# A change to a kernel

A Trainium2 kernel in raw Bass. Each change is traced through the code before it is run; then its result is given, and at the end why.

## The inputs

The reference program's inputs, by name, type and shape:

~~~text
L0_attn_x: float32 [2, 1024, 128]
L0_attn_w_qkv: float32 [384, 128]
L0_attn_w_out: float32 [128, 128]
L0_attn_b_out: float32 [128]
L0_ffn_Wg: float32 [128, 8]
L0_ffn_w1: float32 [128, 512]
L0_ffn_w2: float32 [512, 128]
L1_attn_in_proj_w: float32 [512, 128]
L1_attn_in_proj_b: float32 [512]
L1_attn_conv_w: float32 [256, 1, 4]
L1_attn_conv_b: float32 [256]
L1_attn_x_proj_w: float32 [40, 256]
L1_attn_dt_proj_w: float32 [256, 8]
L1_attn_dt_proj_b: float32 [256]
L1_attn_A_log: float32 [256, 16]
L1_attn_D_param: float32 [256]
L1_attn_out_proj_w: float32 [128, 256]
L1_attn_out_proj_b: float32 [128]
L1_ffn_w_up: float32 [512, 128]
L1_ffn_w_down: float32 [128, 512]
~~~

## The kernel

This version passes the check below. Parts that the changes do not touch are left out, as marked.

~~~python
from contextlib import ExitStack
import concourse.bass as bass
from concourse import mybir
F32 = mybir.dt.float32
BF16 = mybir.dt.bfloat16
ALU = mybir.AluOpType
ACT = mybir.ActivationFunctionType
AX = mybir.AxisListType
P = 128
CH = 512
TPC = CH // P
LN_EPS = 1e-5
RMS_EPS = 1e-8
F32_EPS = 1.1920928955078125e-07
MASKED = -1.0e30
FREE = 2
def macaron_kernel(nc, x_in, w_qkvT, w_outT, b_out, Wg, w1, w2, in_wT, in_b, conv_w, conv_b,
                   xp_wT, dt_wT, dt_b, A_log, D_param, op_wT, op_b, upT, downT, out):
    B, L, D = x_in.shape
    T = B * L
    NT = T // P
    NC = T // CH
    TPB = L // P
    E = Wg.shape[1]
    DFF = w1.shape[1]
    KB = DFF // P
    H, HD, WIN = 16, 8, 64
    JG = 4
    HPG = H // JG
    DI = in_wT.shape[1] // 2
    HV = DI // P
    DC = conv_w.shape[1]
    NS = A_log.shape[1]
    RK = dt_wT.shape[0]
# ... lines 35 to 37 left out
    with ExitStack() as ctx:
        def sb(name, shape, dt=F32):
            return ctx.enter_context(nc.sbuf_tensor(name, shape, dt))
        def sem(name):
            return ctx.enter_context(nc.semaphore(name))
# ... lines 43 to 64 left out
        identb = sb("identb", [P, P], BF16)
        ones = sb("ones", [P, P])
        mask = sb("mask", [P, NT, P], BF16)
        qmask = sb("qmask", [P, HPG])
# ... lines 69 to 97 left out
        qm = sb("qm", [P, HPG, P])
        kT = sb("kT", [P, P // 2 + P])
        ssub = sb("ssub", [P, JG, HPG * P])
        pT = sb("pT", [P, 2, HPG * P])
        smax = sb("smax", [P, H])
# ... lines 103 to 118 left out
        va = du[:, :, :].rearrange("p q (s h e) -> p q s h e", s=2, h=H)
# ... lines 120 to 124 left out
        bank = [ctx.enter_context(nc.psum_tensor(f"bank{i}", [P, 512], F32)) for i in range(4)]
        bk45 = ctx.enter_context(nc.psum_tensor("bk45", [P, 1024], F32))
        bk67 = ctx.enter_context(nc.psum_tensor("bk67", [P, 1024], F32))
        psT, psD = bk45[:, 0:512], bk45[:, 512:1024]
        psG, psQ = bk67[:, 0:512], bk67[:, 512:1024]
# ... lines 130 to 133 left out
        set_attn = sem("set_attn")
# ... lines 135 to 141 left out
        def layer_norm_semaphores(name, ternary=False):
            return {
                "stats": sem(name + "_stats"),
                "ln_step": sem(name + "_lnstep"),
                "nscale": sem(name + "_nscale") if ternary else None,
                "veps": sem(name + "_veps"),
                "rstd": sem(name + "_rstd"),
                "xn": sem(name + "_xn"),
                "xpose": sem(name + "_xpose"),
            }
        class Ffn:
            def __init__(self, name, ternary, w_up, w_down, func):
# ... lines 154 to 167 left out
                else:
                    self.logit = sem(name + "_logit")
                    self.topd = sem(name + "_topd")
                    self.tope = sem(name + "_tope")
                    self.scale = sem(name + "_scale")
        moe0 = Ffn("moe0", False, w1s, w2s, ACT.Relu)
        moe1 = Ffn("moe1", False, w1s, w2s, ACT.Relu)
        ter0 = Ffn("ter0", True, wup, wdn, ACT.Gelu)
        ter1 = Ffn("ter1", True, wup, wdn, ACT.Gelu)
        at = {k: sem("at_" + k) for k in (
            "xw", "xsh", "qkv", "qk", "v", "s", "max", "nmax", "exp",
            "rden", "p", "pt", "pts", "pvg", "pv", "cx", "op", "xupd", "ksh")} | layer_norm_semaphores("at")
        m1 = {k: sem("m1_" + k) for k in (
            "xT", "proj", "xb", "cstep", "conv", "u", "g")} | layer_norm_semaphores("m1")
# ... lines 182 to 188 left out
        def xs(tok0, n):
            return x[:, bass.ds(tok0, n)]
        carried = [0]
        def carry_wait_vector():
            carried[0] += 1
            nc.vector.tensor_copy(carrier[:, carried[0]:carried[0] + 1], half[:, 0:1])
        def stepper(eng, s, base):
            count = [0]
            def link(ins):
                count[0] += 1
                ins.then_inc(s, 1)
                eng.wait_ge(s, base + count[0])
            return link
        LN_DVE = {False: 1, True: 4}
        def ln_stats(dve, r, idx, tok0, nt, ternary):
            link = stepper(dve, r["ln_step"], idx * LN_DVE[ternary])
            for i in range(nt):
                last = nc.vector.bn_stats(stats[:, i, :], xs(tok0 + i * D, D))
            link(last)
            carry_wait_vector()
            for i in range(nt):
                last = nc.vector.bn_aggr(mv[:, i, :], stats[:, i, :])
            last.then_inc(r["stats"], 1)
        def ln_apply(dve, r, idx, tok0, nt, ternary):
            dve.wait_ge(r["rstd"], idx + 1)
            scale = powers[:, 0:nt]
            if ternary:
                link = stepper(dve, r["ln_step"], idx * LN_DVE[ternary] + 1)
                link(nc.vector.tensor_tensor(rr[:, 0:nt], powers[:, TPC:TPC + nt], powers[:, 0:nt], ALU.mult))
                carry_wait_vector()
                nc.vector.tensor_scalar(rr[:, 0:nt], rr[:, 0:nt], RMS_EPS, None, ALU.add).then_inc(r["ln_step"], 1)
                dve.wait_ge(r["ln_step"], idx * LN_DVE[ternary] + 3)
                nc.vector.reciprocal(sd[:, 0:nt], rr[:, 0:nt]).then_inc(r["ln_step"], 1)
                dve.wait_ge(r["ln_step"], idx * LN_DVE[ternary] + 4)
                scale = nscale[:, 0:nt]
                nc.vector.tensor_tensor(scale, powers[:, 0:nt], sd[:, 0:nt], ALU.mult).then_inc(r["nscale"], 1)
                dve.wait_ge(r["nscale"], idx + 1)
            if not isinstance(idx, int) or idx > 0:
                dve.wait_ge(r["xpose"], idx)
            for i in range(nt):
                last = nc.vector.tensor_scalar(xn[:, i * D:(i + 1) * D], xs(tok0 + i * D, D), mv[:, i, 0:1],
                                               scale[:, i:i + 1], ALU.subtract, ALU.mult)
            last.then_inc(r["xn"], 1)
        def ln_pool(pool, r, idx, nt, ternary):
            pool.wait_ge(r["stats"], idx + 1)
            last = nc.gpsimd.tensor_tensor(veps[:, 0:nt], mv[:, 0:nt, 1], lneps[:, 0:nt], ALU.add)
            n = nt
            if ternary:
                last = nc.gpsimd.tensor_tensor(veps[:, TPC:2 * TPC], mv[:, :, 1], zeros[:, 0:TPC], ALU.add)
                n = 2 * TPC
            last.then_inc(r["veps"], 1)
            pool.wait_ge(r["veps"], idx + 1)
            nc.gpsimd.tensor_tensor(powers[:, 0:n], veps[:, 0:n], lnpow[:, 0:n], ALU.pow).then_inc(r["rstd"], 1)
        def ffn_vector(dve, f, before, count):
            dve.wait_ge(before, count)
            def gate(c):
# ... lines 245 to 255 left out
                link(nc.vector.tensor_tensor(g12[:, :, :], tope[:, :, 0:2],
                                             gz[:, 1, :].rearrange("p (i o) -> p i o", o=1).to_broadcast([P, TPC, 2]),
                                             ALU.mult))
                link(nc.vector.tensor_tensor(gz[:, 2, :], g12[:, :, 0], g12[:, :, 1], ALU.add))
                link(nc.vector.tensor_scalar(gz[:, 3, :], gz[:, 2, :], F32_EPS, 2.0, ALU.max, ALU.mult))
                link(nc.vector.reciprocal(gz[:, 4, :], gz[:, 3, :]))
                link(nc.vector.tensor_tensor(gn[:, :, :], g12[:, :, :],
                                             gz[:, 4, :].rearrange("p (i o) -> p i o", o=1).to_broadcast([P, TPC, 2]),
                                             ALU.mult))
                nc.vector.tensor_tensor(gs[:, :], gn[:, :, 0], gn[:, :, 1], ALU.add).then_inc(f.scale, 1)
            def rms(c):
                link = stepper(dve, f.gstep, c * 2)
                dve.wait_ge(f.ssq, c + 1 + FREE)
                nc.vector.tensor_scalar(gz[:, 0, :], psG[:, 0:TPC], 1.0 / DFF, None, ALU.mult).then_inc(f.gsum, 1)
                dve.wait_ge(f.rms, c + 1)
                link(nc.vector.tensor_scalar(gz[:, 2, :], gz[:, 1, :], RMS_EPS, 2.0, ALU.add, ALU.mult))
                link(nc.vector.reciprocal(gs[:, :], gz[:, 2, :]))
            def update(c):
                dve.wait_ge(f.down, c + 1)
                if not f.ternary:
                    dve.wait_ge(f.scale, c + 1)
                for i in range(TPC):
                    at_ = c * CH + i * D
                    last = nc.vector.scalar_tensor_tensor(out=xs(at_, D), in0=psD[:, i * D:(i + 1) * D],
                                                          scalar=gs[:, i:i + 1], in1=xs(at_, D),
                                                          op0=ALU.mult, op1=ALU.add)
                last.then_inc(f.xupd, 1)
            side = rms if f.ternary else gate
            t_ = f.ternary
            ln_stats(dve, f.ln, 0, 0, TPC, t_)
# ... lines 286 to 296 left out
        def ffn_pool(pool, f):
            def squares(c):
                for k in range(KB):
                    pool.wait_ge(f.h, c * KB + k + 1)
                    if not isinstance(c, int) or c > 0:
                        pool.wait_ge(f.ssq, c + FREE)
                    nc.gpsimd.tensor_tensor(hsq[:, k, :], hT[:, k, :], hT[:, k, :], ALU.mult).then_inc(f.hsq, 1)
            def root(c):
                pool.wait_ge(f.gsum, c + 1)
                nc.gpsimd.tensor_tensor(gz[:, 1, :], gz[:, 0, :], half[:, 0:TPC], ALU.pow).then_inc(f.rms, 1)
# ... lines 307 to 318 left out
        def transposes(pe, xn_s, xpose_s, xT_s, idx):
            pe.wait_ge(xn_s, idx + 1)
            if not isinstance(idx, int) or idx > 0:
                pe.wait_ge(xT_s, idx)
            for i in range(TPC):
                last = nc.tensor.transpose(psT[:, i * P:(i + 1) * P], xn[:, i * P:(i + 1) * P], ident[:, :])
            last.then_inc(xpose_s, 1)
        def ffn_tensor(pe, f):
            def up(c):
                pe.wait_ge(f.xT, c + 1)
                if not f.ternary:
                    if not isinstance(c, int) or c > 0:
                        pe.wait_ge(f.topd, c + FREE)
                    for i in range(TPC):
                        last = nc.tensor.matmul(psG[:, i * 8:(i + 1) * 8], xT[:, i * P:(i + 1) * P], wg[:, :],
                                                start=True, stop=True)
                    last.then_inc(f.logit, 1)
                for k in range(KB):
                    nc.tensor.matmul(bank[k][:, :], f.w_up[:, k * P:(k + 1) * P], xT[:, :],
                                     start=True, stop=True).then_inc(f.up, 1)
            def down(c):
                if not isinstance(c, int) or c > 0:
                    pe.wait_ge(f.xupd, c + FREE)
                for k in range(KB):
                    pe.wait_ge(f.h, c * KB + k + 1)
                    for i in range(TPC):
                        last = nc.tensor.matmul(psD[:, i * P:(i + 1) * P], hT[:, k, i * P:(i + 1) * P],
                                                f.w_down[:, k, :], start=(k == 0 and i == 0), stop=(k == KB - 1),
                                                skip_group_check=True)
                last.then_inc(f.down, 1)
                if f.ternary:
                    for k in range(KB):
                        pe.wait_ge(f.hsq, c * KB + k + 1)
                        for i in range(TPC):
                            last = nc.tensor.matmul(psG[:, i:i + 1], hsq[:, k, i * P:(i + 1) * P], ones[:, 0:1],
                                                    start=(k == 0 and i == 0), stop=(k == KB - 1),
                                                    skip_group_check=True)
                    last.then_inc(f.ssq, 1)
            transposes(pe, f.xn, f.xpose, f.xT, 0)
            with pe.Fori(0, NC - 1) as c:
                up(c)
                transposes(pe, f.xn, f.xpose, f.xT, c + 1)
                down(c)
            up(NC - 1)
            down(NC - 1)
        def copy_xT(act, xpose_s, xT_s, used_s, used, idx):
            act.wait_ge(xpose_s, idx + 1)
            if not isinstance(idx, int) or idx > 0:
                act.wait_ge(used_s, used)
            nc.scalar.copy(xT[:, :], psT).then_inc(xT_s, 1)
        def ffn_scalar(act, f):
            def hidden(c):
                for k in range(KB):
                    act.wait_ge(f.up, c * KB + k + 1)
                    nc.scalar.activation(hT[:, k, :], bank[k][:, :], f.func).then_inc(f.h, 1)
            def gate(c):
                act.wait_ge(f.topd, c + 1 + FREE)
                nc.scalar.activation(tope[:, :, :], topd[:, :, :], ACT.Exp).then_inc(f.tope, 1)
            if f.ternary:
                nc.scalar.preload_act_table(f.func)
            copy_xT(act, f.xpose, f.xT, f.up, 0, 0)
            with act.Fori(0, NC - 1) as c:
                hidden(c)
                copy_xT(act, f.xpose, f.xT, f.up, (c + 1) * KB, c + 1)
                if not f.ternary:
                    gate(c)
            hidden(NC - 1)
            if not f.ternary:
                gate(NC - 1)
        def is_tile(t):
            return not isinstance(t, int) or 0 <= t < NT
        def after(t):
            return not isinstance(t, int) or t >= 0
        def over_tiles(eng, body):
            body(0, 0)
            body(1, 1)
            with eng.Fori(0, NT // 2 - 2) as pair:
                for q in range(2):
                    body(pair * 2 + 2 + q, q)
            for t in range(NT - 2, NT + 2):
                body(t, t % 2)
        scores_bank = [bank[0], bank[1], bank[2], bank[0]]
        def attn_vector(dve):
            dve.wait_ge(moe0.xupd, NC + FREE)
            psP = bank[3][:, P:2 * P]
            def context(t):
                dve.wait_ge(at["pv"], t + 1)
                nc.vector.tensor_copy(cxT[:, :], psD).then_inc(at["cx"], 1)
            def maxima(t, j):
                heads = slice(j * HPG, (j + 1) * HPG)
                dve.wait_ge(at["s"], t * JG + j + 1)
                nc.vector.tensor_reduce(smax[:, heads], scores_bank[j][:, :].rearrange("p (a k) -> p a k", a=HPG),
                                        AX.X, ALU.max).then_inc(at["max"], 1)
                dve.wait_ge(at["max"], t * JG + j + 1)
                nc.vector.tensor_scalar(nmax[:, heads], smax[:, heads], -1.0, None, ALU.mult).then_inc(at["nmax"], 1)
            def sums(t, j):
                heads = slice(j * HPG, (j + 1) * HPG)
                dve.wait_ge(at["exp"], t * JG + j + 1)
                nc.vector.reciprocal(rden[:, heads], den[:, heads]).then_inc(at["rden"], 1)
            def update(t):
                dve.wait_ge(at["op"], t + 1)
                nc.vector.tensor_tensor(xs(t * D, D), psP, xs(t * D, D), ALU.add).then_inc(at["xupd"], 1)
            def body(t, q):
                if after(t - 2):
                    context(t - 2)
                if is_tile(t + 1):
                    ln_stats(dve, at, t + 1, t * D + D, 1, False)
                if is_tile(t):
                    maxima(t, 0)
                if is_tile(t + 1):
                    ln_apply(dve, at, t + 1, t * D + D, 1, False)
                if is_tile(t):
                    maxima(t, 1)
                    sums(t, 0)
                if after(t - 2):
                    update(t - 2)
                if is_tile(t):
                    maxima(t, 2)
                    sums(t, 1)
                    maxima(t, 3)
                    sums(t, 2)
                    sums(t, 3)
            ln_stats(dve, at, 0, 0, 1, False)
            ln_apply(dve, at, 0, 0, 1, False)
            over_tiles(dve, body)
        def attn_pool(pool):
            ln_pool(pool, at, 0, 1, False)
            def tile(t):
                if is_tile(t + 1):
                    ln_pool(pool, at, t + 1, 1, False)
                for j in range(JG):
                    probs = ssub[:, j, :].rearrange("p (a k) -> p a k", a=HPG)
                    r = rden[:, j * HPG:(j + 1) * HPG].rearrange("p (a o) -> p a o", o=1).to_broadcast([P, HPG, P])
                    pool.wait_ge(at["rden"], t * JG + j + 1)
                    nc.gpsimd.tensor_tensor(probs, probs, r, ALU.mult).then_inc(at["p"], 1)
            with pool.Fori(0, NT - 1) as t:
                tile(t)
            tile(NT - 1)
        def attn_tensor(pe):
            psX = bank[3][:, 0:P]
            psP = bank[3][:, P:2 * P]
            psPT = [psT, psG]
            def xpose(t):
                pe.wait_ge(at["xn"], t + 1)
                if after(t - 3):
                    pe.wait_ge(at["xupd"], t - 2)
                nc.tensor.transpose(psX, xn[:, 0:P], ident[:, :]).then_inc(at["xpose"], 1)
            def qkv(t):
                pe.wait_ge(at["xw"], t + 1)
                if not isinstance(t, int) or t > 0:
                    pe.wait_ge(at["qk"], t)
                    pe.wait_ge(at["v"], t)
                for n in range(2):
                    nc.tensor.matmul(psQ[:, n * P:(n + 1) * P], wqkv[:, n * P:(n + 1) * P], xw[:, 64:64 + P],
                                     start=True, stop=True)
                for s in range(2):
                    last = nc.tensor.matmul(psQ[:, (2 + s) * P:(3 + s) * P], xw[:, 64 * s:64 * s + P],
                                            wqkv[:, 2 * P:3 * P], start=True, stop=True)
                last.then_inc(at["qkv"], 1)
            def scores(t, j0):
                if j0 == 0:
                    pe.wait_ge(at["qk"], t + 1)
                for j in (j0, j0 + 1):
                    if j == JG - 1:
                        pe.wait_ge(at["exp"], t * JG + 1)
                    elif after(t - 1):
                        pe.wait_ge(at["exp"], t * JG - (0, 2, 1)[j])
                    nc.tensor.matmul(scores_bank[j][:, :].rearrange("p (a k) -> p a k", a=HPG), identb[:, :],
                                     mask[:, bass.ds(t, 1), :].to_broadcast([P, HPG, P]),
                                     start=True, stop=False, skip_group_check=True)
                for a in range(HPG):
                    for j in (j0, j0 + 1):
                        for s in range(2):
                            last = nc.tensor.matmul(scores_bank[j][64 * s:64 * s + 64, a * P:(a + 1) * P],
                                                    qm[32 * j:32 * j + 32, a, 64 * s:64 * s + 64],
                                                    kT[32 * j:32 * j + 32, 64 * s:64 * s + P],
                                                    start=False, stop=True, skip_group_check=True)
                        if a == HPG - 1:
                            last.then_inc(at["s"], 1)
            def prob_t(t, j):
                pe.wait_ge(at["p"], t * JG + j + 1)
                if j >= 2:
                    pe.wait_ge(at["pts"], t * JG + j - 1)
                elif not isinstance(t, int) or t > 0:
                    pe.wait_ge(at["pts"], t * JG + j - 1)
                for a in range(HPG):
                    last = nc.tensor.transpose(psPT[j % 2][:, a * P:(a + 1) * P], ssub[:, j, a * P:(a + 1) * P],
                                               ident[:, :])
                last.then_inc(at["pt"], 1)
            def values(t, q, j):
                pe.wait_ge(at["pts"], t * JG + j + 1)
                if j == 0:
                    pe.wait_ge(at["v"], t + 1)
                    if after(t - 1):
                        pe.wait_ge(at["cx"], t)
                for s in range(2):
                    for a in range(HPG):
                        last = nc.tensor.matmul(psD[32 * a:32 * a + 32, j * P + 64 * s:j * P + 64 * s + 64],
                                                va[:, q, s, j * HPG + a, :],
                                                pT[:, j % 2, a * P + 64 * s:a * P + 64 * s + 64],
                                                start=True, stop=True, skip_group_check=True)
                if j == JG - 1:
                    last.then_inc(at["pv"], 1)
                else:
                    last.then_inc(at["pvg"], 1)
            def body(t, q):
                if is_tile(t - 1):
                    prob_t(t - 1, 0)
                    prob_t(t - 1, 1)
                if is_tile(t):
                    scores(t, 0)
                if after(t - 2):
                    project(t - 2)
                if is_tile(t - 1):
                    values(t - 1, 1 - q, 0)
                    prob_t(t - 1, 2)
                    values(t - 1, 1 - q, 1)
                    prob_t(t - 1, 3)
                if is_tile(t + 1):
                    xpose(t + 1)
                if is_tile(t):
                    scores(t, 2)
                if is_tile(t + 1):
                    qkv(t + 1)
                if is_tile(t - 1):
                    values(t - 1, 1 - q, 2)
                    values(t - 1, 1 - q, 3)
            def project(t):
                pe.wait_ge(at["cx"], t + 1)
                for j in range(JG):
                    nc.tensor.matmul(psP, cxT[:, j * P:(j + 1) * P], wo[:, j, :], start=(j == 0), stop=False)
                nc.tensor.matmul(psP, ones[0:1, :], bo[0:1, :], start=False, stop=True).then_inc(at["op"], 1)
            xpose(0)
            qkv(0)
            over_tiles(pe, body)
        def attn_scalar(act):
            psX = bank[3][:, 0:P]
            psPT = [psT, psG]
            def copy_x(t):
                if not isinstance(t, int) or t > 0:
                    act.wait_ge(at["qkv"], t)
                    nc.scalar.copy(xw[:, 0:64], xw[:, P:P + 64]).then_inc(at["xsh"], 1)
                    act.wait_ge(at["xsh"], t)
                act.wait_ge(at["xpose"], t + 1)
                nc.scalar.copy(xw[:, 64:64 + P], psX).then_inc(at["xw"], 1)
            def copy_qk(t):
                act.wait_ge(at["qkv"], t + 1)
                if not isinstance(t, int) or t > 0:
                    act.wait_ge(at["s"], t * JG)
                    nc.scalar.copy(kT[:, 0:64], kT[:, P:P + 64]).then_inc(at["ksh"], 1)
                for a in range(HPG):
                    nc.scalar.activation(qm[:, a, :], psQ[:, 0:P], ACT.Copy, scale=qmask[:, a:a + 1])
                if not isinstance(t, int) or t > 0:
                    act.wait_ge(at["ksh"], t)
                nc.scalar.copy(kT[:, 64:64 + P], psQ[:, P:2 * P]).then_inc(at["qk"], 1)
            def copy_v(t, q):
                act.wait_ge(at["qkv"], t + 1)
                if after(t - 2):
                    act.wait_ge(at["pv"], t - 1)
                nc.scalar.copy(va[:, q, :, :, 0:HD], psQ[:, 2 * P:4 * P].rearrange("p (s h e) -> p s h e", s=2, e=HD)
                               ).then_inc(at["v"], 1)
            def probs(t, j):
                act.wait_ge(at["nmax"], t * JG + j + 1)
                if after(t - 1):
                    act.wait_ge(at["pt"], t * JG - JG + j + 1)
                for a in range(HPG):
                    h = j * HPG + a
                    last = nc.scalar.activation(ssub[:, j, a * P:(a + 1) * P], scores_bank[j][:, a * P:(a + 1) * P],
                                                ACT.Exp, bias=nmax[:, h:h + 1], accum_out=den[:, h:h + 1])
                last.then_inc(at["exp"], 1)
            def probs_t(t, j):
                act.wait_ge(at["pt"], t * JG + j + 1)
                if j >= 2:
                    act.wait_ge(at["pvg"], t * (JG - 1) + j - 1)
                elif not isinstance(t, int) or t > 0:
                    act.wait_ge(at["pv"], t)
                nc.scalar.copy(pT[:, j % 2, :], psPT[j % 2]).then_inc(at["pts"], 1)
            def body(t, q):
                before, here, behind = is_tile(t - 1), is_tile(t), is_tile(t + 1)
                if before:
                    probs_t(t - 1, 0)
                    probs_t(t - 1, 1)
                if here:
                    probs(t, 0)
                if before:
                    probs_t(t - 1, 2)
                if here:
                    probs(t, 1)
                if before:
                    probs_t(t - 1, 3)
                if behind:
                    copy_x(t + 1)
                if here:
                    probs(t, 2)
                if behind:
                    copy_qk(t + 1)
                if here:
                    probs(t, 3)
                if behind:
                    copy_v(t + 1, 1 - q)
            copy_x(0)
            copy_qk(0)
            copy_v(0, 0)
            over_tiles(act, body)
        CPB = L // CH
        PROJ = 2 * HV
        def ssm1_vector(dve):
            dve.wait_ge(ter0.xupd, NC + FREE)
            def ln(c):
                ln_stats(dve, m1, c, c * CH, TPC, False)
                ln_apply(dve, m1, c, c * CH, TPC, False)
            def conv(c, r):
                link = stepper(dve, m1["cstep"], c * (DC - 1))
                dve.wait_ge(m1["xb"], (c + 1) * HV + FREE)
                if not isinstance(c, int) or c > 0:
                    dve.wait_ge(m1["u"], c + FREE)
                for k in range(DC):
                    for h in range(HV):
                        src = xb[:, r, h, k:k + CH]
                        if k == 0:
                            last = nc.vector.tensor_scalar(cacc[:, h, :], src, cw[:, h, k:k + 1], cb[:, h:h + 1],
                                                           ALU.mult, ALU.add)
                        else:
                            last = nc.vector.scalar_tensor_tensor(out=cacc[:, h, :], in0=src, scalar=cw[:, h, k:k + 1],
                                                                  in1=cacc[:, h, :], op0=ALU.mult, op1=ALU.add)
                    if k < DC - 1:
                        link(last)
                last.then_inc(m1["conv"], 1)
            ln(0)
            with dve.Fori(0, B - 1) as b:
                for r in range(CPB):
                    ln(b * CPB + r + 1)
                    conv(b * CPB + r, r)
            c0 = (B - 1) * CPB
            for r in range(CPB):
                if r < CPB - 1:
                    ln(c0 + r + 1)
                conv(c0 + r, r)
        def ssm1_pool(pool):
            with pool.Fori(0, NC) as c:
                ln_pool(pool, m1, c, TPC, False)
        def ssm1_tensor(pe):
            def proj(c):
                pe.wait_ge(m1["xT"], c + 1)
                if not isinstance(c, int) or c > 0:
                    pe.wait_ge(m1["xb"], c * HV + FREE)
                    pe.wait_ge(m1["g"], c + FREE)
                for k in range(PROJ):
                    nc.tensor.matmul(bank[k][:, :], win[:, k * P:(k + 1) * P], xT[:, :],
                                     start=True, stop=True).then_inc(m1["proj"], 1)
            transposes(pe, m1["xn"], m1["xpose"], m1["xT"], 0)
# ... lines 670 to 673 left out
        def ssm1_scalar(act):
            def chunk(c, r, last):
                if r > 0:
                    act.wait_ge(m1["xb"], c * HV + FREE)
                    for h in range(HV):
                        i = nc.scalar.copy(xb[:, r, h, 0:DC - 1], xb[:, r - 1, h, CH:CH + DC - 1])
                for h in range(HV):
                    act.wait_ge(m1["proj"], c * PROJ + h + 1)
                    nc.scalar.activation(xb[:, r, h, DC - 1:], bank[h][:, :], ACT.Identity,
                                         bias=bin_[:, h:h + 1]).then_inc(m1["xb"], 1)
                act.wait_ge(m1["proj"], (c + 1) * PROJ)
                for h in range(HV):
                    i = nc.scalar.activation(g[:, h, bass.ds(c * CH, CH)], bank[HV + h][:, :], ACT.Silu,
                                             bias=bin_[:, HV + h:HV + h + 1])
                i.then_inc(m1["g"], 1)
                if not last:
                    copy_xT(act, m1["xpose"], m1["xT"], m1["proj"], (c + 1) * PROJ, c + 1)
                act.wait_ge(m1["conv"], c + 1)
# ... lines 692 to 701 left out
        def ssm2_vector(dve):
            with dve.Fori(0, B) as b:
# ... lines 704 to 712 left out
                for h in range(HV):
                    for r in range(CPB):
                        last = nc.vector.tensor_scalar(delta[:, h, r * CH:(r + 1) * CH], bank[h * CPB + r][:, :],
                                                       bdt[:, h:h + 1], 0.0, ALU.add, ALU.max)
                link(last)
# ... lines 718 to 723 left out
                nc.vector.tensor_tensor(du[:, :, :], delta[:, :, :], u[:, :, bass.ds(b * L, L)],
                                        ALU.mult).then_inc(m2["delta"], 1)
                dve.wait_ge(m2["delta"], b + 1)
                carry_wait_vector()
                with dve.Fori(0, NS // 2) as pair:
                    for q in range(2):
                        k = b * NS + pair * 2 + q
                        dve.wait_ge(m2["B"], k + 1)
                        for h in range(HV):
                            dve.wait_ge(scanned[h], k + FREE)
                            nc.vector.tensor_tensor(dBu[:, h, :], bk45[:, :], du[:, h, :], ALU.mult
                                                    ).then_inc(m2["mul"], 1)
                        for h in range(HV):
# ... lines 737 to 739 left out
                            nc.vector.tensor_tensor_scan(hst[q][:, h, :], dA[q][:, h, :], dBu[:, h, :], 0.0,
                                                         ALU.mult, ALU.add).then_inc(scanned[h], 1)
                for h in range(HV):
                    dve.wait_ge(reduced[h], (b + 1) * NS + FREE)
                    for r in range(CPB):
                        last = nc.vector.tensor_tensor(hC[:, h, r * CH:(r + 1) * CH], bank[h * CPB + r][:, :],
                                                       g[:, h, bass.ds(b * L + r * CH, CH)], ALU.mult)
                last.then_inc(m2["yg"], 1)
                dve.wait_ge(m2["op"], b + 1)
                nc.vector.tensor_tensor(xs(b * L, L), bk45[:, :], xs(b * L, L), ALU.add).then_inc(m2["xupd"], 1)
        def ssm2_pool(pool):
            with pool.Fori(0, B) as b:
                with pool.Fori(0, NS // 2) as pair:
                    for q in range(2):
                        k = b * NS + pair * 2 + q
                        pool.wait_ge(m2["Cs"], k + 1 + FREE)
                        for h in range(HV):
                            pool.wait_ge(scanned[h], k + 1 + FREE)
                            pool.wait_ge(reduced[h], k + FREE)
                            nc.gpsimd.tensor_tensor(hC[:, h, :], hst[q][:, h, :], Cs[:, q, :], ALU.mult
                                                    ).then_inc(hC_done[h], 1)
        def ssm2_tensor(pe):
            pe.wait_ge(m1["u"], NC + FREE)
            with pe.Fori(0, B) as b:
                pe.wait_ge(m2["xupd"], b + FREE)
                for r in range(CPB):
                    for h in range(HV):
                        last = nc.tensor.matmul(bk45[0:KS3 + RK, r * CH:(r + 1) * CH], wx[:, h, :],
                                                u[:, h, bass.ds(b * L + r * CH, CH)], start=(h == 0), stop=(h == HV - 1))
                last.then_inc(m2["xp"], 1)
                pe.wait_ge(m2["xd"], b + 1)
                for h in range(HV):
                    for r in range(CPB):
                        last = nc.tensor.matmul(bank[h * CPB + r][:, :], wdt[KS3:KS3 + RK, h * P:(h + 1) * P],
                                                xd[KS3:KS3 + RK, r * CH:(r + 1) * CH], start=True, stop=True)
                last.then_inc(m2["dt"], 1)
                pe.wait_ge(m2["r3"], b + 1)
                pe.wait_ge(m2["delta"], b + 1)
                for h in range(HV):
                    for r in range(CPB):
                        nc.tensor.matmul(bank[h * CPB + r][:, :], diagD[:, h, :], u[:, h, bass.ds(b * L + r * CH, CH)],
                                         start=True, stop=False, skip_group_check=True)
                def spread_B(n):
                    k = b * NS + n
                    pe.wait_ge(m2["mul"], k * HV + FREE)
                    for r in range(CPB):
                        last = nc.tensor.matmul(bk45[:, r * CH:(r + 1) * CH], sel[:, n, :], s3[:, r * CH:(r + 1) * CH],
                                                start=True, stop=True)
                    last.then_inc(m2["B"], 1)
                def spread_C(n):
                    k = b * NS + n
                    pe.wait_ge(m2["Cs"], k + FREE)
                    for r in range(CPB):
                        last = nc.tensor.matmul(bk67[:, r * CH:(r + 1) * CH], sel[:, n + NS, :],
                                                s3[:, r * CH:(r + 1) * CH], start=True, stop=True)
                    last.then_inc(m2["C"], 1)
                def reduce(n, h):
                    pe.wait_ge(hC_done[h], b * NS + n + 1 + FREE)
                    for r in range(CPB):
                        last = nc.tensor.matmul(bank[h * CPB + r][:, :], ident[:, :], hC[:, h, r * CH:(r + 1) * CH],
                                                start=False, stop=True, skip_group_check=True)
                    last.then_inc(reduced[h], 1)
# ... lines 802 to 813 left out
                for t in range(TPB):
                    o = bk45[:, t * P:(t + 1) * P]
                    nc.tensor.matmul(o, ones[0:1, :], bop[0:1, :], start=True, stop=False)
                    for h in range(HV):
                        last = nc.tensor.matmul(o, hC[:, h, t * P:(t + 1) * P], wop[:, h, :],
                                                start=False, stop=(h == HV - 1))
                last.then_inc(m2["op"], 1)
        def ssm2_scalar(act):
            nc.scalar.preload_act_table_set("natural_log_exp_and_others")
            with act.Fori(0, B) as b:
                act.wait_ge(m2["xp"], b + 1)
                nc.scalar.copy(hi3[:, :], bk45[0:KS3, :])
                nc.scalar.copy(xd[KS3:KS3 + RK, :], bk45[KS3:KS3 + RK, :]).then_inc(m2["xd"], 1)
                act.wait_ge(m2["dt"], b + 1)
                for h in range(HV):
                    for r in range(CPB):
                        last = nc.scalar.activation(ea[:, h, r * CH:(r + 1) * CH], bank[h * CPB + r][:, :], ACT.Abs,
                                                    bias=bdt[:, h:h + 1])
                last.then_inc(m2["ea"], 1)
                act.wait_ge(m2["ea"], b + 1)
                nc.scalar.activation(eb[:, :, :], ea[:, :, :], ACT.Exp, scale=-1.0).then_inc(m2["eb"], 1)
                act.wait_ge(m2["eb"], b + 1)
                nc.scalar.activation(du[:, :, :], eb[:, :, :], ACT.Ln, bias=1.0).then_inc(m2["ln"], 1)
                act.wait_ge(m2["delta"], b + 1)
                with act.Fori(0, NS // 2) as pair:
                    for q in range(2):
                        n = pair * 2 + q
                        k = b * NS + n
                        for h in range(HV):
                            act.wait_ge(scanned[h], k - 1 + FREE)
                            nc.scalar.activation(dA[q][:, h, :], delta[:, h, :], ACT.Exp,
                                                 scale=aneg[:, bass.ds(n + h * NS, 1)]).then_inc(dA_done[h], 1)
                        act.wait_ge(m2["C"], k + 1)
                        for h in range(HV):
                            act.wait_ge(hC_done[h], k - 1 + FREE)
                        nc.scalar.copy(Cs[:, q, :], bk67[:, :]).then_inc(m2["Cs"], 1)
        def weights_vector(dve):
            dve.wait_ge(w_in, 16 * len(loads))
# ... lines 852 to 907 left out
        def _(pool):
            link = stepper(pool, set_pool_step, 0)
            def select(t, op, fill, base, pattern, mult):
                link(nc.gpsimd.affine_select(out=t, in_=t, compare_op=op, fill=fill, base=base, pattern=pattern,
                                             channel_multiplier=mult))
# ... lines 913 to 937 left out
            link(nc.gpsimd.memset(kT[:, :], 0.0))
            nc.gpsimd.memset(va[:, :, :, :, :], 1.0).then_inc(set_attn, 1)
            attn_pool(pool)
            link(nc.gpsimd.memset(xb[:, :, :, :], 0.0))
# ... lines 942 to 953 left out
        def _(act):
# ... lines 955 to 959 left out
            nc.scalar.activation(aneg[:, :], alog[:, :], ACT.Exp).then_inc(set_act, 1)
            act.wait_ge(set_attn, 1)
            attn_scalar(act)
            ffn_scalar(act, moe1)
# ... lines 964 to 969 left out
        def _(dve):
            dve.wait_ge(set_pool, 1)
            ffn_vector(dve, moe0, x_inp, 16 * NC)
            weights_vector(dve)
            attn_vector(dve)
            ffn_vector(dve, moe1, at["xupd"], NT)
            ffn_vector(dve, ter0, moe1.xupd, NC + FREE)
            ssm1_vector(dve)
            ssm2_vector(dve)
            ffn_vector(dve, ter1, m2["xupd"], B + FREE)
        @block.tensor
        def _(pe):
# ... lines 982 to 984 left out
            pe.wait_ge(set_dve_step, 1)
            nc.tensor.matmul(psG[:, 0:2], ones[:, :], asum[:, :], start=True, stop=True).then_inc(set_pe, 1)
            pe.wait_ge(set_dve, 1)
            pe.wait_ge(w_in, 16 * len(loads))
            pe.wait_ge(set_attn, 1)
            attn_tensor(pe)
            ffn_tensor(pe, moe1)
# ... lines 992 to 996 left out
def kernel(**inputs):
# ... lines 998 to 1001 left out
    def turned(name):
        return _np.ascontiguousarray(_np.asarray(inputs[name]).T)
    def plain(name):
        return _np.ascontiguousarray(inputs[name])
    def columns(name):
        return _np.ascontiguousarray(_np.asarray(inputs[name]).reshape(-1, P).T)
# ... lines 1008 to 1020 left out
    args = [nc.dram_tensor(f"in_{n}_dram", a.shape, _mybir.dt.from_np(a.dtype), kind="ExternalInput").ap()
            for n, a in ins]
    x0 = ins[0][1]
    args.append(nc.dram_tensor("out_dram", x0.shape, _mybir.dt.from_np(x0.dtype), kind="ExternalOutput").ap())
# ... lines 1025 to 1028 left out
~~~

## The check

Each version is built for the chip and then run in the instruction-level simulator with its race detector on. The run must end, and the outputs must be finite and agree with the reference within bounds. A version can fail by a data race, a semaphore race, a deadlock, NaN or inf, wrong values, a read of memory that it has not written, or a refusal by the build. The simulator fills memory that was never written with NaN and refuses most reads of bytes that still belong to an earlier tile.

## Change 1, to the kernel above

~~~diff
--- before.py
+++ after.py
@@ -397,17 +397,16 @@
                     body(pair * 2 + 2 + q, q)
             for t in range(NT - 2, NT + 2):
                 body(t, t % 2)
-        scores_bank = [bank[0], bank[1], bank[2], bank[0]]
+        psX, psP = psQ[:, 0:P], psQ[:, P:2 * P]
         def attn_vector(dve):
             dve.wait_ge(moe0.xupd, NC + FREE)
-            psP = bank[3][:, P:2 * P]
             def context(t):
                 dve.wait_ge(at["pv"], t + 1)
                 nc.vector.tensor_copy(cxT[:, :], psD).then_inc(at["cx"], 1)
             def maxima(t, j):
                 heads = slice(j * HPG, (j + 1) * HPG)
                 dve.wait_ge(at["s"], t * JG + j + 1)
-                nc.vector.tensor_reduce(smax[:, heads], scores_bank[j][:, :].rearrange("p (a k) -> p a k", a=HPG),
+                nc.vector.tensor_reduce(smax[:, heads], bank[j][:, :].rearrange("p (a k) -> p a k", a=HPG),
                                         AX.X, ALU.max).then_inc(at["max"], 1)
                 dve.wait_ge(at["max"], t * JG + j + 1)
                 nc.vector.tensor_scalar(nmax[:, heads], smax[:, heads], -1.0, None, ALU.mult).then_inc(at["nmax"], 1)
@@ -415,6 +414,16 @@
                 heads = slice(j * HPG, (j + 1) * HPG)
                 dve.wait_ge(at["exp"], t * JG + j + 1)
                 nc.vector.reciprocal(rden[:, heads], den[:, heads]).then_inc(at["rden"], 1)
+            def copy_qk(t):
+                dve.wait_ge(at["qkv"], t + 1)
+                if after(t - 1):
+                    dve.wait_ge(at["s"], t * JG)
+                    nc.vector.tensor_copy(kT[:, 0:64], kT[:, P:P + 64]).then_inc(at["ksh"], 1)
+                for a in range(HPG):
+                    nc.vector.tensor_scalar(qm[:, a, :], psQ[:, 0:P], qmask[:, a:a + 1], None, ALU.mult)
+                if after(t - 1):
+                    dve.wait_ge(at["ksh"], t)
+                nc.vector.tensor_copy(kT[:, 64:64 + P], psQ[:, P:2 * P]).then_inc(at["qk"], 1)
             def update(t):
                 dve.wait_ge(at["op"], t + 1)
                 nc.vector.tensor_tensor(xs(t * D, D), psP, xs(t * D, D), ALU.add).then_inc(at["xupd"], 1)
@@ -436,10 +445,15 @@
                     maxima(t, 2)
                     sums(t, 1)
                     maxima(t, 3)
+                if is_tile(t + 1):
+                    copy_qk(t + 1)
+                if is_tile(t):
                     sums(t, 2)
                     sums(t, 3)
             ln_stats(dve, at, 0, 0, 1, False)
             ln_apply(dve, at, 0, 0, 1, False)
+            dve.wait_ge(set_attn, 1)
+            copy_qk(0)
             over_tiles(dve, body)
         def attn_pool(pool):
             ln_pool(pool, at, 0, 1, False)
@@ -455,19 +469,19 @@
                 tile(t)
             tile(NT - 1)
         def attn_tensor(pe):
-            psX = bank[3][:, 0:P]
-            psP = bank[3][:, P:2 * P]
             psPT = [psT, psG]
+            def bank_free(t):
+                if after(t - 1):
+                    pe.wait_ge(at["qk"], t)
+                    pe.wait_ge(at["v"], t)
             def xpose(t):
                 pe.wait_ge(at["xn"], t + 1)
                 if after(t - 3):
                     pe.wait_ge(at["xupd"], t - 2)
+                bank_free(t)
                 nc.tensor.transpose(psX, xn[:, 0:P], ident[:, :]).then_inc(at["xpose"], 1)
             def qkv(t):
                 pe.wait_ge(at["xw"], t + 1)
-                if not isinstance(t, int) or t > 0:
-                    pe.wait_ge(at["qk"], t)
-                    pe.wait_ge(at["v"], t)
                 for n in range(2):
                     nc.tensor.matmul(psQ[:, n * P:(n + 1) * P], wqkv[:, n * P:(n + 1) * P], xw[:, 64:64 + P],
                                      start=True, stop=True)
@@ -479,17 +493,15 @@
                 if j0 == 0:
                     pe.wait_ge(at["qk"], t + 1)
                 for j in (j0, j0 + 1):
-                    if j == JG - 1:
-                        pe.wait_ge(at["exp"], t * JG + 1)
-                    elif after(t - 1):
-                        pe.wait_ge(at["exp"], t * JG - (0, 2, 1)[j])
-                    nc.tensor.matmul(scores_bank[j][:, :].rearrange("p (a k) -> p a k", a=HPG), identb[:, :],
+                    if after(t - 1):
+                        pe.wait_ge(at["exp"], t * JG - JG + j + 1)
+                    nc.tensor.matmul(bank[j][:, :].rearrange("p (a k) -> p a k", a=HPG), identb[:, :],
                                      mask[:, bass.ds(t, 1), :].to_broadcast([P, HPG, P]),
                                      start=True, stop=False, skip_group_check=True)
                 for a in range(HPG):
                     for j in (j0, j0 + 1):
                         for s in range(2):
-                            last = nc.tensor.matmul(scores_bank[j][64 * s:64 * s + 64, a * P:(a + 1) * P],
+                            last = nc.tensor.matmul(bank[j][64 * s:64 * s + 64, a * P:(a + 1) * P],
                                                     qm[32 * j:32 * j + 32, a, 64 * s:64 * s + 64],
                                                     kT[32 * j:32 * j + 32, 64 * s:64 * s + P],
                                                     start=False, stop=True, skip_group_check=True)
@@ -545,6 +557,7 @@
                     values(t - 1, 1 - q, 3)
             def project(t):
                 pe.wait_ge(at["cx"], t + 1)
+                bank_free(min(t + 3, NT) if isinstance(t, int) else t + 3)
                 for j in range(JG):
                     nc.tensor.matmul(psP, cxT[:, j * P:(j + 1) * P], wo[:, j, :], start=(j == 0), stop=False)
                 nc.tensor.matmul(psP, ones[0:1, :], bo[0:1, :], start=False, stop=True).then_inc(at["op"], 1)
@@ -552,7 +565,6 @@
             qkv(0)
             over_tiles(pe, body)
         def attn_scalar(act):
-            psX = bank[3][:, 0:P]
             psPT = [psT, psG]
             def copy_x(t):
                 if not isinstance(t, int) or t > 0:
@@ -561,16 +573,6 @@
                     act.wait_ge(at["xsh"], t)
                 act.wait_ge(at["xpose"], t + 1)
                 nc.scalar.copy(xw[:, 64:64 + P], psX).then_inc(at["xw"], 1)
-            def copy_qk(t):
-                act.wait_ge(at["qkv"], t + 1)
-                if not isinstance(t, int) or t > 0:
-                    act.wait_ge(at["s"], t * JG)
-                    nc.scalar.copy(kT[:, 0:64], kT[:, P:P + 64]).then_inc(at["ksh"], 1)
-                for a in range(HPG):
-                    nc.scalar.activation(qm[:, a, :], psQ[:, 0:P], ACT.Copy, scale=qmask[:, a:a + 1])
-                if not isinstance(t, int) or t > 0:
-                    act.wait_ge(at["ksh"], t)
-                nc.scalar.copy(kT[:, 64:64 + P], psQ[:, P:2 * P]).then_inc(at["qk"], 1)
             def copy_v(t, q):
                 act.wait_ge(at["qkv"], t + 1)
                 if after(t - 2):
@@ -583,7 +585,7 @@
                     act.wait_ge(at["pt"], t * JG - JG + j + 1)
                 for a in range(HPG):
                     h = j * HPG + a
-                    last = nc.scalar.activation(ssub[:, j, a * P:(a + 1) * P], scores_bank[j][:, a * P:(a + 1) * P],
+                    last = nc.scalar.activation(ssub[:, j, a * P:(a + 1) * P], bank[j][:, a * P:(a + 1) * P],
                                                 ACT.Exp, bias=nmax[:, h:h + 1], accum_out=den[:, h:h + 1])
                 last.then_inc(at["exp"], 1)
             def probs_t(t, j):
@@ -610,14 +612,11 @@
                     copy_x(t + 1)
                 if here:
                     probs(t, 2)
-                if behind:
-                    copy_qk(t + 1)
                 if here:
                     probs(t, 3)
                 if behind:
                     copy_v(t + 1, 1 - q)
             copy_x(0)
-            copy_qk(0)
             copy_v(0, 0)
             over_tiles(act, body)
         CPB = L // CH
~~~

### Trace

1. The diff, in order.
 - `scores_bank` goes. Scores use `bank[j]`, so `bank[3]` now holds j=3. `psX` and `psP` move from `bank[3]` to `psQ[:, 0:P]` and `psQ[:, P:2*P]`.
 - `copy_qk` moves from the scalar to the vector queue (`tensor_copy`, `tensor_scalar` with `qmask`), touching `kT`, `qm`, `ksh`, `qk`. It is called after `maxima(t, 3)` and once before `over_tiles`, behind a new wait on `set_attn`.
 - `sums(t, 2)` and `sums(t, 3)` now follow `copy_qk(t + 1)`.
 - On tensor, `bank_free(t)` waits `qk >= t` and `v >= t`. It is added to `xpose` and `project`, and the same waits leave `qkv`.
 - The `exp` waits of `scores` become `t*JG - JG + j + 1` for every j.
 - On scalar, `copy_qk` is removed with its waits on `qkv`, `s` and `ksh`. `probs` reads `bank[j]`.

2. Scores banks. Is each of the four free when rewritten? At t=0 there is no wait. `bank[3]` was last read by moe0's `hidden`, and moe0's `down` waited on `f.h` on the same tensor queue. At t=5, j=3, the wait is `exp >= 5*4-4+4 = 20`, which is all of tile 4. At t=5, j=0 it is 17, which is probs(4, 0). The vector reader of the bank precedes that `exp` through `nmax`. The old extra waits existed because `bank[0]` served twice; it no longer does. After attention, moe1's `up` follows `xn`, which follows `xupd >= NT`, so the last `probs` read is over. Closed.

3. `psX` against `psP`, now in one bank with the qkv output. Tensor `body(5)` runs `project(3)`, with `cx >= 4` and `bank_free(6)`: `qk >= 6`, `v >= 6`. Both copies of tile 5 are therefore complete before psP is overwritten. Then `xpose(6)` waits `xupd >= 4`, so `update(3)` has read psP, and `bank_free(6)` again. `qkv(6)` waits `xw >= 7`, so copy_x(6) has read psX. The qk and v waits removed from `qkv` are thus met earlier, in `xpose`. Closed by `bank_free(t)` before the transpose.

4. First and last trips of that bank. `xpose(0)` has no predecessor in psQ in the printed lines. `xpose(1)` waits `qk >= 1`, `v >= 1`. `project(0)` in body(2) waits for 3 and 3, produced in body(1) of the other queues. In the tail, `project(NT-2)` uses `min(NT+1, NT) = NT`, and exactly NT increments exist. For `project(NT-1)`, is `update(NT-2)` finished? It waits `cx >= NT`, and `context(NT-1)` stands after `update(NT-2)` on the strict FIFO vector queue. Closed.

5. Accumulation bits. `project` opens with `start=(j == 0)` and writes 128 columns of psQ. The start clears the whole bank's bits, but no other group there is open: every qkv matmul has start and stop, and the five matmuls of `project` are consecutive. The bank-3 scores begin with a whole-bank mask matmul carrying `start=True`. Sound.

6. Deadlock through the new position of `sums`? Vector body(t) waits in `copy_qk(t+1)` for `qkv >= t+2`. That needs copy_x(t+1) on scalar, behind `probs_t(t-1, 3)`, which needs `prob_t(t-1, 3)`, hence `p` from `sums(t-1, 3)`, already issued in vector body(t-1). It also needs `xpose(t+1)`, with `xn >= t+2` from this body's earlier `ln_apply` and `xupd >= t-1` from this body's earlier `update(t-2)`. `scores(t, 2)` needs only exp of tile t-1. No edge returns to `sums(t, 2)`. Pool's `ln_pool(t+1)` precedes the rden waits of tile t and follows those of t-1. At startup, `set_attn` is raised before `attn_pool`, which the vector queue already needed for `rstd`. No cycle.

7. `kT` and `qm` on the new engine. Before overwriting, the vector waits `s >= t*JG`, so tensor reads are over. Is the read of `kT[:, P:P + 64]` after the same engine's write a hazard, since vector program order alone does not make it safe? For t=1, `s >= 4` was reached by scores(0), which waited `qk >= 1`, incremented by that very write. The wait chain supplies completion. `dve.wait_ge(at["ksh"], t)` separates the shift's read from the next overwrite. At t=0, `kT[:, 0:64]` is zero from pool, covered by `dve.wait_ge(set_attn, 1)`. `qmask`'s writer is left out and cannot be checked.

8. Legality. `tensor_copy` and `tensor_scalar` each have one PSUM input and write fp32 SBUF; the pointer scalar is `[P, 1]`. `update` has one PSUM tensor and one SBUF tensor. All 4-byte types. No space grows. `qk` and `ksh` are each incremented by one engine only, in queue order.

9. Readers of psQ after `qkv`. Is anything between the vector and the scalar reads? Vector: `dve.wait_ge(at["qkv"], t + 1)`, then `s >= t*JG`, then reads of `psQ[:, 0:P]` and `psQ[:, P:2 * P]`. Scalar: `act.wait_ge(at["qkv"], t + 1)`, then `pv >= t-1`, then a read of `psQ[:, 2 * P:4 * P]`. At t=0 both wait for `qkv >= 1` and, apart from set_attn, already due, nothing else. Both start on the same increment: four tensor_scalars and a copy against one 256-column copy, all on 128 partitions of one bank.

10. Is there an indirect order? `v` is waited on only by tensor, and so is `qk`. For t=6, scalar reaches `copy_v(6)` after `probs(5, 3)`, which needs nmax of tile 5, j=3; vector starts `copy_qk(6)` right after that same nmax. Neither waits for the other, and tensor needs both before releasing anything later. The pair stays unordered on every tile. Before the change both were on the scalar queue, so the case did not exist.

11. Does it matter for two reads in disjoint columns? The Trainium skill's PSUM page says two engines on one bank and 32-partition quadrant collide, ScalarE read with VectorE read included, whether or not the bytes coincide, and that readers then mostly get wrong data. By that rule this is a PSUM bank conflict. The bytes are only read, so an ordinary byte-overlap test would find nothing; the outcome depends on bank-level treatment of reads. The printed attention code that passes orders its shared-bank accesses: psX and psP by `xupd`, and maxima against probs by `nmax`.

12. Weighing. Bank reuse, counts, startup, tail and the accumulation groups close. The one open place is copy_qk on vector beside copy_v on scalar, first met at tile 0 and repeated on each tile. The forecast is a bank conflict reported there. A pass remains quite possible if read against read is not treated as a conflict.

Verdict before the run: it fails with a data race (chance of passing: 42 in 100).

### Result

The version failed with a data race.

~~~text
PsumBankConflict: PSUM bank conflict (core 0): Activation READ(bk67) and the earlier DVE READ(bk67) both use PSUM bank 7, partitions 0-31, and nothing orders them: the earlier instruction is DVE instruction #146 and engine Activation is only synchronized with DVE instructions through #141.
Prior Instruction I-1443 : DVE TensorCopy out=[dt.float32@kT_set+64:[[192, 128], [1, 128]]] in=[dt.float32@bk67_set+640:[[1024, 128], [1, 128]]]  update:S[at_qk]++1
Current Instruction I-555 : ACT TensorCopy wait:S[at_qkv]>=1 out=[dt.float32@du_set:[[2048, 128], [32, 32], [1, 8]]] in=[dt.float32@bk67_set+768:[[1024, 128], [1, 256]]]  update:S[at_v]++1
~~~

## Trying a fix

Step 9 found this. DVE I-1443 reads bk67_set+640 in `copy_qk(0)`; Activation I-555 reads +768 in `copy_v(0, 0)`, waiting only for `at_qkv` >= 1. Bank 7 needs an order; `copy_v` must wait for `qk`, because `copy_qk` waits for nothing that `copy_v` supplies.

~~~diff
--- before.py
+++ after.py
@@ -576,4 +576,5 @@
             def copy_v(t, q):
                 act.wait_ge(at["qkv"], t + 1)
+                act.wait_ge(at["qk"], t + 1)
                 if after(t - 2):
                     act.wait_ge(at["pv"], t - 1)
~~~

The `qk` increment on the last DVE read of each tile now precedes the scalar read of bank 7. No cycle appears: `copy_qk(t + 1)` needs `qkv` and tile t's scores, both available before `copy_v(t + 1)`. `qk` rises on DVE alone, once per tile, so its counts reach NT. `bank_free` orders later `psX` and `psP` uses. The remaining risk is a fault on a later tile that the first stop hid. Chance of passing: 88 in 100.

The patched version passed the check.

The run confirms that `qk` orders the two readers of the bank, without deadlock or a further report; the patched version was not run on a chip. The patch cures the fault, keeps `copy_qk` on vector and gives up the overlap of `copy_qk` and `copy_v` within a tile. "`copy_qk` waits for nothing that `copy_v` supplies" holds only within one tile: `copy_qk(t + 1)` needs `qkv(t + 1)`, which follows `bank_free(t + 1)` in `xpose`, a wait for `v` >= t + 1.

## Why change 1 failed

The deciding rule, given by the message and the Trainium skill's PSUM page, is that two engines may not use one bank and quadrant unordered, even read against read. Before the change both copies stood in the scalar queue, on one engine, and the rule is between two engines.

A chip would likely be harmed too (not run): ScalarE and VectorE reads that overlap there raise `PSUM_COLLISION`, and the readers mostly get wrong data. Whether these two overlap depends on the schedule.

The trace in hindsight. Steps 9 to 11 decided it, and their finding holds.

Step 10 has one false clause, "tensor needs both before releasing anything later". In tensor `body(t)`, `scores(t, 0)` waits for `at["qk"]` >= t + 1 but not for `v` of that tile, and raises `at["s"]` for j=0 and j=1 before `project(t - 2)` calls `bank_free(t + 1)`, which waits for `v`. The finding does not depend on it.

The result settles the doubt of steps 11 and 12: the checker works by bank and counts reads. The `qmask` writer in step 7 rested on left-out lines; the patched version passed with that read on vector. Step 8 overstates slightly: the shift `nc.vector.tensor_copy(kT[:, 0:64], kT[:, P:P + 64])` has no PSUM input, which is legal too. No second fault showed once this one was cured, which bears out the closing of the other questions.

To carry over. When one of several copies out of a PSUM bank moves to another engine, check that every access to that bank and quadrant by another engine, read or write, is ordered against it, even if all only read and their columns are disjoint. A shared producer semaphore releases both engines and orders neither.
